# A change to a kernel

A Trainium2 kernel in raw Bass. Each change is traced through the code before it is run; then its result is given, and at the end why.

## The inputs

From the reference program:

~~~python
kernel_name = 'mk_flamingo_gated_d1_seqx_r4_7a1491'
~~~

The reference program's inputs, by name, type and shape:

~~~text
x: float32 [16, 112, 256]
ctx_1024: float32 [16, 375, 256]
mask_Bx1xSxS2_if1: int32 [16, 1, 112, 375]
g_xattn: float32 [1]
g_ffn: float32 [1]
L0_xattn_Wq: float32 [256, 256]
L0_xattn_bq: float32 [256]
L0_xattn_Wo: float32 [256, 256]
L0_xattn_bo: float32 [256]
L0_ffn_rhs: float32 [256, 256]
~~~

## The kernel

This version passes the check below. Parts that the changes do not touch are left out, as marked.

~~~python
from contextlib import ExitStack
import concourse.bass as bass
from concourse import mybir
F32 = mybir.dt.float32
BF16 = mybir.dt.bfloat16
I32 = mybir.dt.int32
ALU = mybir.AluOpType
ACT = mybir.ActivationFunctionType
AX_X = mybir.AxisListType.X
MASKED = -(2.0 ** 100)
ROUND = 1.5 * 2.0 ** 23
INT8_MAX = 127.0
LN_EPS = 1e-5
AMAX_FLOOR = 1e-12
LOWEST = -3.0e38
HI, MID, LO = 0, 1, 2
Q_PARTS = (HI, HI, HI, MID, MID, LO)
K_PARTS = (HI, MID, LO, HI, MID, HI)
def flamingo_gated_block(nc, x, ctx_t, mask, g_xattn, g_ffn, wq_t, bq, wo_t, bo, rhs_t, out):
    NB, S, D = x.shape
    KEYS = mask.shape[2]
    P = 128
    DC = D // P
    H = 16
    DK = D // H
    HH = H // 2
    KPAD = 384
    KC = KPAD // P
    CHUNK = [min(P, KEYS - c * P) for c in range(KC)]
    G = 4
    NG = H // G
    UNITS = NG * KC
    TERMS = DK * len(Q_PARTS)
    STACK = TERMS + 3
    VW = DK + 1
    NR, NT, NP_ = 3, 2, 4
    MB = 4
    assert NB % MB == 0 and NB % 2 == 0
    with ExitStack() as stack_:
        def sb(name, shape, dt=F32):
            return stack_.enter_context(nc.sbuf_tensor(name, shape, dt))
        def bank(name):
            return stack_.enter_context(nc.psum_tensor(name, [P, 512], F32))
        def sem(name):
            return stack_.enter_context(nc.semaphore(name))
# ... lines 46 to 53 left out
        bo_row = sb("bo_row", [S, D])
        gates = sb("gates", [S, 2])
        tanh_g = sb("tanh_g", [S, 2])
# ... lines 57 to 64 left out
        scale_row = sb("scale_row", [S, D])
        minus_half = sb("minus_half", [S, 1])
        minus_one = sb("minus_one", [S, 1])
        x_sb = sb("x_sb", [S, 2, 2, D])
        x_bo = sb("x_bo", [S, 6, D])
        ctx_sb = sb("ctx_sb", [P, 2, DC, KEYS])
        mask_sb = sb("mask_sb", [S, 2, MB, KEYS], I32)
        penalty = sb("penalty", [S, NB, KPAD], BF16)
        masked_any = sb("masked_any", [S, NB])
        masked_row = sb("masked_row", [S, 1])
        masked_min = sb("masked_min", [1, 1])
        masked_flag = sb("masked_flag", [1, 1], I32)
        stats1 = sb("stats1", [S, 6])
# ... lines 78 to 87 left out
        k_part = sb("k_part", [P, 2, 3, DC, 2, KPAD], BF16)
        q_stack = sb("q_stack", [P, 2, H, 2, S], BF16)
        k_stack = sb("k_stack", [P, 2, H, 2, KPAD], BF16)
        v_ones = sb("v_ones", [P, 4, KC, H, VW])
        masked_scores = sb("masked_scores", [S, NR, KEYS], BF16)
        row_max = sb("row_max", [S, 2, H])
        m_rest = sb("m_rest", [S, HH])
        m_part = sb("m_part", [S, 2, 3, HH], BF16)
        m_t = sb("m_t", [3 * HH, 2, S], BF16)
        p_t = sb("p_t", [P, NP_, G * S])
        o_t = sb("o_t", [P, NG * S])
        inv_sum = sb("inv_sum", [S, H])
        attn = sb("attn", [S, D])
# ... lines 101 to 115 left out
        q_int_t = sb("q_int_t", [P, DC, S], BF16)
        ffn = sb("ffn", [S, D])
        final = sb("final", [S, 2, 2, D])
        rows_ps = [bank(f"rows_ps{i}") for i in range(NR)]
        st_ps = [bank(f"st_ps{i}") for i in range(NT)]
        o_ps = bank("o_ps")
        job_ps = [bank(f"job_ps{i}") for i in range(2)]
        s_wq = sem("wq_loaded")
        s_weights = sem("weights_loaded")
        s_ident = sem("ident_ready")
        s_const = sem("constants_ready")
        s_ones = sem("ones_rows_landed")
        s_bias = sem("scaled_bias_ready")
        s_tanh = sem("tanh_ready")
        s_bo = sem("gated_bo_ready")
        s_rhs = sem("rhs_quantised")
        s_rhs_t = sem("rhs_transposed")
        s_diag = sem("scale_diag_ready")
        s_scale = sem("scale_broadcast")
        s_setup = sem("setup_banks_read")
        s_x = [sem(f"x_loaded{i}") for i in range(2)]
        s_ctx = [sem(f"ctx_loaded{i}") for i in range(2)]
        s_mask = [sem(f"mask_loaded{i}") for i in range(2)]
        s_kst = [[sem(f"k_stack_landed{a}{i}") for i in range(2)] for a in range(DC)]
        s_qst = [[sem(f"q_stack_landed{a}{i}") for i in range(2)] for a in range(DC)]
        s_mrow = [[sem(f"max_rows_landed{a}{i}") for i in range(2)] for a in range(DC)]
        s_any = sem("masked_any_ready")
        s_any_t = sem("masked_any_transposed")
        s_flag = sem("masked_flag_ready")
# ... lines 145 to 149 left out
        s_pen = sem("penalty_ready")
# ... lines 151 to 153 left out
        s_max = sem("row_max_ready")
        s_mpart = sem("max_parts_ready")
        s_st = sem("scores_t_ready")
# ... lines 157 to 169 left out
        JOBS = {
            0: [("k0", 4)], 1: [("m1", 0)], 2: [("xt", 4), ("q8", -2)], 3: [("ot", -1)], 4: [("qp", 4)],
            5: [("nt", -1), ("ff", -2)], 6: [("k1", 4)], 7: [], 8: [("m0", 1), ("wo", -1)],
            9: [("v0", 3)], 10: [("v1", 3)], 11: [("v2", 3)],
        }
        PERIODS = range(-5, NB + 2)
        MASK_PERIODS = (-5, -4, -3, -2)
        ROW_HEADS = (1, 2, 1, 2, 1, 1, 1, 2, 1, 2, 1, 1)
        KINDS = [k for u in range(UNITS) for k, _ in JOBS[u]]
        s_job = {k: sem(f"job_{k}_ready") for k in KINDS}
        s_read = {k: sem(f"job_{k}_read") for k in KINDS}
        order = [(k, t + lag) for t in PERIODS for u in range(UNITS) for k, lag in JOBS[u]
                 if 0 <= t + lag < NB]
        job_at = {job: i for i, job in enumerate(order)}
        def job_bank(kind, b):
            return job_ps[job_at[(kind, b)] % 2]
        def has(b):
            return 0 <= b < NB
        def heads_in(u):
            return range(sum(ROW_HEADS[:u]), sum(ROW_HEADS[:u + 1]))
        def stacked(eng, landed, j, blocks):
            for a in range(DC):
                eng.wait_ge(landed[a][j % 2], 16 * blocks * (j // 2 + 1))
        block = stack_.enter_context(nc.Block())
        @block.sync
        def _(sp):
            def load_x(j):
                if j >= 2:
                    sp.wait_ge(s_y, 2 * (j - 1))
                    sp.wait_ge(s_xbo, 2 * (j - 1))
                sp.dma_start(x_sb[:, j % 2, :, :], x[2 * j:2 * j + 2].rearrange("b s d -> s b d")
                             ).then_inc(s_x[j % 2], 16)
            def load_ctx(b):
                if b >= 2:
                    sp.wait_ge(s_job["k1"], b - 1)
                sp.dma_start(ctx_sb[:, b % 2, :, :], ctx_t[b]).then_inc(s_ctx[b % 2], 16)
            def load_masks(i):
                if i >= 2:
                    sp.wait_ge(s_pen, i - 1)
                sp.dma_start(mask_sb[:, i % 2, :, :], mask[MB * i:MB * (i + 1)].rearrange("b s k -> s b k")
                             ).then_inc(s_mask[i % 2], 16)
            def fill_stacks(j, a):
                for parts, src, dst, landed, ready in ((K_PARTS, k_part, k_stack, s_kst, (s_khi, s_kmid, s_klo)),
                                                       (Q_PARTS, q_part, q_stack, s_qst, (s_qhi, s_qmid, s_qlo))):
                    for part in (HI, MID, LO):
                        sp.wait_ge(ready[part], 2 * j + 2)
                        for i in [i for i, p in enumerate(parts) if p == part]:
                            sp.dma_start(
                                dst[DK * i:DK * (i + 1), j % 2, HH * a:HH * (a + 1), :, :
                                    ].rearrange("d h b n -> d (h b n)"),
                                src[:, j % 2, part, a, :, :].rearrange("p b n -> p (b n)")
                            ).then_inc(landed[a][j % 2], 16)
            load_x(0)
            load_ctx(0)
            sp.dma_start(wq_sb[:], wq_t).then_inc(s_wq, 16)
            sp.dma_start(bq_sb[:], bq).then_inc(s_wq, 16)
            load_ctx(1)
            load_masks(0)
            load_x(1)
            for dst, src in ((wo_sb, wo_t), (rhs_sb, rhs_t)):
                sp.dma_start(dst[:], src).then_inc(s_weights, 16)
            sp.dma_start(bo_row[:], bo.partition_broadcast(S)).then_inc(s_weights, 16)
            sp.dma_start(gates[:, 0:1], g_xattn.partition_broadcast(S)).then_inc(s_weights, 16)
            sp.dma_start(gates[:, 1:2], g_ffn.partition_broadcast(S)).then_inc(s_weights, 16)
            load_masks(1)
            for t in PERIODS:
                if t % 2 == 0 and 2 <= (t + 6) // 2 < NB // 2:
                    load_x((t + 6) // 2)
                if 2 <= t + 5 < NB:
                    load_ctx(t + 5)
                if t in (-3, -2) and MB * (t + 5) < NB:
                    load_masks(t + 5)
                if t % 2 == 0 and has(t + 2):
                    j = (t + 2) // 2
                    if j == 0:
                        sp.wait_ge(s_const, 3)
                        for i in range(TERMS, STACK):
                            sp.dma_start(k_stack[i:i + 1, :, :, :, :].rearrange("p j h b n -> p (j h b n)"),
                                         ones_bf[:, :]).then_inc(s_ones, 16)
                    if j >= 2:
                        sp.wait_ge(s_st, 2 * UNITS * (j - 1))
                    for a in range(DC):
                        fill_stacks(j, a)
                b = t - 2
                if b == NB - 2:
                    sp.wait_ge(s_final, b + 1)
                    sp.dma_start(out[b], final[:, b // 2 % 2, 0, :]).then_inc(s_out[b // 2 % 2], 16)
                elif b == NB - 1:
                    sp.wait_ge(s_final, b + 1)
                    sp.dma_start(out[b], final[:, b // 2 % 2, 1, :]).then_inc(s_out[b // 2 % 2], 16)
                elif has(b) and b % 2 == 1:
                    sp.wait_ge(s_final, b + 1)
                    sp.dma_start(out[b - 1:b + 1].rearrange("b s d -> s b d"), final[:, b // 2 % 2, :, :]
                                 ).then_inc(s_out[b // 2 % 2], 16)
            stores = [16 * len(range(i, NB // 2, 2)) for i in range(2)]
            stores[(NB // 2 - 1) % 2] += 16
            for i in range(2):
                sp.wait_ge(s_out[i], stores[i])
        @block.tensor
        def _(pe):
            def bank_free(kind, b):
                i = job_at[(kind, b)]
                if i >= 2:
                    k, bb = order[i - 2]
                    pe.wait_ge(s_read[k], bb + 1)
            def mm(out_, lhs_t, rhs, start=True, stop=True):
                return nc.tensor.matmul(out_, lhs_t, rhs, start=start, stop=stop, skip_group_check=True)
            def k_projection(b, a):
                pe.wait_ge(s_ctx[b % 2], 16 * (b // 2 + 1))
                for c in range(DC):
                    ins = mm(job_bank(f"k{a}", b)[:, 0:KEYS], wq_sb[:, c, a * P:(a + 1) * P],
                             ctx_sb[:, b % 2, c, :], c == 0, c == DC - 1)
                return ins
            def v_transpose(b, c):
                pe.wait_ge(s_read["k1"], b + 1)
                for a in range(DC):
                    ins = nc.tensor.transpose(job_bank(f"v{c}", b)[0:CHUNK[c], a * P:(a + 1) * P],
                                              k32[:, b % 2, a, c * P:c * P + CHUNK[c]], ident[:, :])
                return ins
            def y_transpose(b):
                pe.wait_ge(s_y, b + 1)
                for c in range(DC):
                    ins = nc.tensor.transpose(job_bank("xt", b)[:, c * S:(c + 1) * S],
                                              y_sb[:, c * P:(c + 1) * P], ident[0:S, 0:S])
                return ins
# ... lines 295 to 301 left out
            def max_transpose(b, a):
                pe.wait_ge(s_mpart, 2 * b + a + 1)
                return nc.tensor.transpose(job_bank(f"m{a}", b)[0:3 * HH, 0:S // 2].bitcast(BF16),
                                           m_part[:, a, :, :].rearrange("q n h -> q (n h)"),
                                           ident_bf[0:S, 0:S])
            def o_transpose(b):
                pe.wait_ge(s_o, b + 1)
                for g in range(NG):
                    ins = nc.tensor.transpose(job_bank("ot", b)[0:S, g * P:(g + 1) * P],
                                              o_t[:, g * S:(g + 1) * S], ident[:, :])
                return ins
# ... lines 313 to 318 left out
            def out_projection(b):
                pe.wait_ge(s_read["nt"], b + 1)
                for c in range(DC):
                    ins = mm(job_bank("wo", b)[0:S, 0:D], attn_t[:, c, :], wo_sb[:, c, :], c == 0, c == DC - 1)
                return ins
# ... lines 324 to 330 left out
            def ffn_product(b):
                pe.wait_ge(s_read["q8"], b + 1)
                for c in range(DC):
                    ins = mm(job_bank("ff", b)[0:S, 0:D], q_int_t[:, c, :], rhs_q[:, c, :], c == 0, c == DC - 1)
                return ins
# ... lines 336 to 380 left out
            def ffn_weight():
                pe.wait_ge(s_rhs, 1)
                for c in range(DC):
                    for a in range(DC):
                        ins = nc.tensor.transpose(
                            rows_ps[0][:, (c * D + a * P) // 2:(c * D + (a + 1) * P) // 2].bitcast(BF16),
                            rhs_qt[:, a, c * P:(c + 1) * P], ident_bf[:, :])
                ins.then_inc(s_rhs_t, 1)
                pe.wait_ge(s_diag, 1)
                for a in range(DC):
                    ins = mm(rows_ps[1][0:S, a * P:(a + 1) * P], ones[:, 0:S], scale_diag[:, a, :])
                ins.then_inc(s_scale, 1)
                pe.wait_ge(s_setup, 2)
            def mask_flag():
                pe.wait_ge(s_any, 1)
                nc.tensor.transpose(rows_ps[0][0:1, 0:S], masked_row[:, :], ident[0:S, 0:S]).then_inc(s_any_t, 1)
                pe.wait_ge(s_flag, 1)
                return pe.value_load(masked_flag[0:1, 0:1], min_val=0, max_val=1)
            def period(t, masked):
                for u in range(UNITS):
# ... lines 401 to 406 left out
                    for kind, lag in JOBS[u]:
                        if has(t + lag):
                            bank_free(kind, t + lag)
                            run[kind](t + lag).then_inc(s_job[kind], 1)
                    if 0 <= n - 1 < UNITS * NB:
                        pv(n - 1)
            pe.wait_ge(s_wq, 32)
            pe.wait_ge(s_ident, 2)
            for t in PERIODS:
                if t == -2:
                    ffn_weight()
                if t == -1:
                    pe.wait_ge(s_ones, 48)
                    pe.wait_ge(s_const, 3)
                    any_masked = mask_flag()
                if -1 <= t < NB:
                    with pe.If(any_masked):
                        period(t, True)
# ... lines 425 to 429 left out
        def _(act):
            step = [0]
            def settle(ins):
                step[0] += 1
                ins.then_inc(s_act, 1)
                act.wait_ge(s_act, step[0])
# ... lines 436 to 470 left out
            def q_copy(b):
# ... lines 472 to 474 left out
                for a in range(DC):
                    ins = nc.scalar.activation(q32[:, a, :], job_bank("qp", b)[:, a * S:(a + 1) * S],
                                               ACT.Identity, bias=bq_scaled[:, a:a + 1], scale=DK ** -0.5)
                ins.then_inc(s_read["qp"], 1)
                act.wait_ge(s_read["qp"], b + 1)
                if b >= 4:
                    stacked(act, s_qst, b // 2 - 2, len(Q_PARTS))
                nc.scalar.copy(q_part[:, b // 2 % 2, HI, :, b % 2, :], q32[:, :, :]).then_inc(s_qhi, 1)
            def max_copy(b, a):
                act.wait_ge(s_job[f"m{a}"], b + 1)
                if b >= 1:
                    act.wait_ge(s_mrow[a][(b - 1) % 2], 16 * ((b - 1) // 2 + 1))
                nc.scalar.copy(m_t[:, a, :], job_bank(f"m{a}", b)[0:3 * HH, 0:S // 2].bitcast(BF16)
                               ).then_inc(s_read[f"m{a}"], 1)
                act.wait_ge(s_read[f"m{a}"], b + 1)
                if b >= 4:
                    act.wait_ge(s_st, UNITS * (b - 3))
                act.dma_start(q_stack[TERMS:STACK, b // 2 % 2, HH * a:HH * (a + 1), b % 2, :],
                              m_t[:, a, :]).then_inc(s_mrow[a][b % 2], 16)
            def o_copy(b):
                act.wait_ge(s_pv, UNITS * (b + 1))
                if b >= 1:
                    act.wait_ge(s_job["ot"], b)
                nc.scalar.copy(o_t[:, :], o_ps[:, 0:NG * S]).then_inc(s_o, 1)
            def attn_copy(b):
                act.wait_ge(s_job["nt"], b + 1)
                if b >= 1:
                    act.wait_ge(s_job["wo"], b)
                nc.scalar.copy(attn_t[:, :, :].rearrange("p c q -> p (c q)"),
                               job_bank("nt", b)[:, 0:DC * S]).then_inc(s_read["nt"], 1)
            def q_int_make(b):
                act.wait_ge(s_qround, b + 1)
                if b >= 1:
                    act.wait_ge(s_job["q8"], b)
                nc.scalar.activation(q_int[:, :], q_round[:, :], ACT.Copy, bias=-ROUND).then_inc(s_qint, 1)
            def q_int_copy(b):
                act.wait_ge(s_job["q8"], b + 1)
                if b >= 1:
                    act.wait_ge(s_job["ff"], b)
                nc.scalar.copy(q_int_t[:, :, :].rearrange("p c q -> p (c q)"),
                               job_bank("q8", b)[:, 0:DC * S // 2].bitcast(BF16)).then_inc(s_read["q8"], 1)
            act.wait_ge(s_wq, 32)
            nc.scalar.mul(bq_scaled[:, :], bq_sb[:, :], DK ** -0.5).then_inc(s_bias, 1)
            act.wait_ge(s_bias, 1)
            act.wait_ge(s_weights, 16 * 5)
            nc.scalar.activation(tanh_g[:, :], gates[:, :], ACT.Tanh).then_inc(s_tanh, 1)
            for t in PERIODS:
                for u in range(UNITS):
                    n = UNITS * t + u
                    if u == 1 and has(t - 1):
                        o_copy(t - 1)
                    if 0 <= n < UNITS * NB:
                        exp(n)
# ... lines 528 to 552 left out
        def _(dve):
            step = [0]
            def settle(ins):
                step[0] += 1
                ins.then_inc(s_dve, 1)
                dve.wait_ge(s_dve, step[0])
            def max_of_row(b, h):
                r = H * b + h
                dve.wait_ge(s_rows, r + 1)
                if h == 0:
                    dve.wait_ge(s_pen, b // MB + 1)
                    if b >= 2:
                        dve.wait_ge(s_mpart, 2 * (b - 1))
                nc.vector.tensor_tensor_reduce(
                    out=masked_scores[:, r % NR, :], in0=rows_ps[r % NR][0:S, 0:KEYS],
                    in1=penalty[:, b, 0:KEYS], scale=1.0, scalar=LOWEST, op0=ALU.add, op1=ALU.max,
                    accum_out=row_max[:, b % 2, h:h + 1]).then_inc(s_max, 1)
            def split_max(b, a):
                m = row_max[:, b % 2, HH * a:HH * (a + 1)]
                dve.wait_ge(s_max, H * b + HH * (a + 1))
                if b >= 1:
                    dve.wait_ge(s_job[f"m{a}"], b)
                settle(nc.vector.tensor_scalar(m_part[:, a, HI, :], m, -1.0, None, ALU.mult))
                settle(nc.vector.scalar_tensor_tensor(out=m_rest[:, :], in0=m, scalar=-1.0,
                                                      in1=m_part[:, a, HI, :], op0=ALU.mult, op1=ALU.subtract))
                settle(nc.vector.tensor_copy(m_part[:, a, MID, :], m_rest[:, :]))
                ins = nc.vector.tensor_tensor(m_part[:, a, LO, :], m_rest[:, :], m_part[:, a, MID, :],
                                              ALU.subtract)
                ins.then_inc(s_mpart, 1)
                dve.wait_ge(s_mpart, 2 * b + a + 1)
            def k_mid(b):
                dve.wait_ge(s_krest, b + 1)
                if b >= 4:
                    stacked(dve, s_kst, b // 2 - 2, len(K_PARTS))
                nc.vector.tensor_copy(k_part[:, b // 2 % 2, MID, :, b % 2, 0:KEYS], k_rest[:, :, :]).then_inc(s_kmid, 1)
            def q_mid(b):
                dve.wait_ge(s_qrest, b + 1)
                if b >= 4:
                    stacked(dve, s_qst, b // 2 - 2, len(Q_PARTS))
                nc.vector.tensor_copy(q_part[:, b // 2 % 2, MID, :, b % 2, :], q_rest[:, :, :]).then_inc(s_qmid, 1)
            def x_statistics(b):
                dve.wait_ge(s_x[b // 2 % 2], 16 * (b // 4 + 1))
                settle(nc.vector.bn_stats(stats1[:, :], x_sb[:, b // 2 % 2, b % 2, :]))
                if b >= 1:
                    dve.wait_ge(s_rstd1, b)
                    dve.wait_ge(s_y, b)
                nc.vector.bn_aggr(mv1[:, :], stats1[:, :]).then_inc(s_stats1, 1)
            def normalise(b):
                dve.wait_ge(s_stats1, b + 1)
                dve.wait_ge(s_rstd1, b + 1)
                if b >= 1:
                    dve.wait_ge(s_job["xt"], b)
                nc.vector.tensor_scalar(y_sb[:, :], x_sb[:, b // 2 % 2, b % 2, :], mv1[:, 0:1], rstd1[:, 0:1],
                                        ALU.subtract, ALU.mult).then_inc(s_y, 1)
            def make_penalties(i):
                bs = slice(MB * i, MB * (i + 1))
                dve.wait_ge(s_mask[i % 2], 16 * (i // 2 + 1))
                nc.vector.tensor_scalar(penalty[:, bs, 0:KEYS], mask_sb[:, i % 2, :, :], 0.0, MASKED,
                                        ALU.is_equal, ALU.mult).then_inc(s_pen, 1)
                dve.wait_ge(s_pen, i + 1)
                settle(nc.vector.tensor_reduce(masked_any[:, bs], penalty[:, bs, 0:KEYS], AX_X, ALU.min))
            def mask_flag():
                nc.vector.tensor_reduce(masked_row[:, :], masked_any[:, :], AX_X, ALU.min).then_inc(s_any, 1)
                dve.wait_ge(s_any_t, 1)
                settle(nc.vector.tensor_reduce(masked_min[:, :], rows_ps[0][0:1, 0:S], AX_X, ALU.min))
                nc.vector.tensor_scalar(masked_flag[:, :], masked_min[:, :], 0.0, None,
                                        ALU.is_lt).then_inc(s_flag, 1)
            def divide_by_sum(b):
                dve.wait_ge(s_job["ot"], b + 1)
                o = job_bank("ot", b)[0:S, :].rearrange("q (h w) -> q h w", h=H)
                settle(nc.vector.reciprocal(inv_sum[:, :], o[:, :, DK]))
                if b >= 1:
                    dve.wait_ge(s_job["nt"], b)
                ins = nc.vector.tensor_tensor(attn[:, :].rearrange("q (h d) -> q h d", h=H), o[:, :, 0:DK],
                                              inv_sum[:, :].unsqueeze(2).to_broadcast([S, H, DK]), ALU.mult)
                ins.then_inc(s_read["ot"], 1)
                dve.wait_ge(s_read["ot"], b + 1)
            def gated_residual(b):
                dve.wait_ge(s_job["wo"], b + 1)
                dve.wait_ge(s_xbo, b + 1)
                if b >= 2:
                    dve.wait_ge(s_final, b - 1)
                nc.vector.scalar_tensor_tensor(out=x1[:, b % 2, :], in0=job_bank("wo", b)[0:S, 0:D],
                                               scalar=tanh_g[:, 0:1], in1=x_bo[:, b % 6, :],
                                               op0=ALU.mult, op1=ALU.add).then_inc(s_read["wo"], 1)
                dve.wait_ge(s_read["wo"], b + 1)
                settle(nc.vector.bn_stats(stats2[:, :], x1[:, b % 2, :]))
            def centre(b):
                if b >= 1:
                    dve.wait_ge(s_toint, b)
                nc.vector.bn_aggr(mv2[:, :], stats2[:, :]).then_inc(s_stats2, 1)
                dve.wait_ge(s_stats2, b + 1)
                settle(nc.vector.tensor_scalar(centred[:, :], x1[:, b % 2, :], mv2[:, 0:1], None, ALU.subtract))
                nc.vector.tensor_reduce(amax[:, :], centred[:, :], AX_X, ALU.max,
                                        apply_absolute_value=True).then_inc(s_amax, 1)
            def round_rows(b):
                dve.wait_ge(s_toint, b + 1)
                settle(nc.vector.tensor_scalar(q_low[:, :], centred[:, :], to_int[:, 0:1], INT8_MAX,
                                               ALU.mult, ALU.min))
                if b >= 1:
                    dve.wait_ge(s_qint, b)
                nc.vector.tensor_scalar(q_round[:, :], q_low[:, :], -INT8_MAX, ROUND,
                                        ALU.max, ALU.add).then_inc(s_qround, 1)
            def ffn_scale(b):
                dve.wait_ge(s_job["ff"], b + 1)
                dve.wait_ge(s_toint, b + 1)
                if b >= 1:
                    dve.wait_ge(s_final, b)
                nc.vector.scalar_tensor_tensor(out=ffn[:, :], in0=job_bank("ff", b)[0:S, 0:D],
                                               scalar=row_scale[:, b % 2:b % 2 + 1], in1=scale_row[:, :],
                                               op0=ALU.mult, op1=ALU.mult).then_inc(s_read["ff"], 1)
            def ffn_weight():
                dve.wait_ge(s_weights, 16 * 5)
                settle(nc.vector.tensor_reduce(rhs_amax[:, :], rhs_sb[:, :, :], AX_X, ALU.max,
                                               apply_absolute_value=True))
                settle(nc.vector.tensor_scalar(rhs_scale[:, :], rhs_amax[:, :], AMAX_FLOOR, 1.0 / INT8_MAX,
                                               ALU.max, ALU.mult))
                settle(nc.vector.reciprocal(rhs_inv[:, :], rhs_scale[:, :]))
                for a in range(DC):
                    ins = nc.vector.tensor_scalar(rhs_round[:, a, :], rhs_sb[:, a, :], rhs_inv[:, a:a + 1],
                                                  INT8_MAX, ALU.mult, ALU.min)
                settle(ins)
                settle(nc.vector.tensor_scalar(rhs_sb[:, :, :], rhs_round[:, :, :], -INT8_MAX, ROUND,
                                               ALU.max, ALU.add))
                nc.vector.tensor_scalar(rhs_qt[:, :, :], rhs_sb[:, :, :], -ROUND, None, ALU.add).then_inc(s_rhs, 1)
                dve.wait_ge(s_ident, 2)
                for a in range(DC):
                    ins = nc.vector.tensor_scalar(scale_diag[:, a, :], ident[:, :], rhs_scale[:, a:a + 1], None,
                                                  ALU.mult)
                ins.then_inc(s_diag, 1)
            def ffn_weight_rows():
                dve.wait_ge(s_rhs_t, 1)
                nc.vector.tensor_copy(rhs_q[:, :, :].rearrange("p c n -> p (c n)"),
                                      rows_ps[0][:, 0:DC * D // 2].bitcast(BF16)).then_inc(s_setup, 1)
                dve.wait_ge(s_scale, 1)
                dve.wait_ge(s_tanh, 1)
                nc.vector.tensor_scalar(scale_row[:, :], rows_ps[1][0:S, 0:D], tanh_g[:, 1:2], None,
                                        ALU.mult).then_inc(s_setup, 1)
                dve.wait_ge(s_setup, 2)
            nc.vector.memset(o_ps[:, :], 0.0).then_inc(s_const, 1)
            nc.vector.memset(v_ones[:, :, :, :, :], 1.0).then_inc(s_const, 1)
            for t in PERIODS:
                if t == -4:
                    dve.wait_ge(s_weights, 16 * 5)
                    dve.wait_ge(s_tanh, 1)
                    nc.vector.tensor_scalar(bo_row[:, :], bo_row[:, :], tanh_g[:, 0:1], None,
                                            ALU.mult).then_inc(s_bo, 1)
                if t == -3:
                    ffn_weight()
                if t == -2:
                    ffn_weight_rows()
                if t == -1:
                    mask_flag()
                for u in range(UNITS):
                    heads = list(heads_in(u)) if has(t + 1) else []
                    if heads:
                        max_of_row(t + 1, heads[0])
                    if u == 0 and has(t):
                        split_max(t, 1)
                    for h in heads[1:]:
                        max_of_row(t + 1, h)
                    if u == 0 and has(t - 2):
                        round_rows(t - 2)
                    if u == 4 and has(t - 1):
                        divide_by_sum(t - 1)
                    if u == 6 and has(t + 1):
                        split_max(t + 1, 0)
                    if u == 6 and has(t + 4):
                        q_mid(t + 4)
                    if u == 6 and has(t - 2):
                        ffn_scale(t - 2)
                    if u == 7 and has(t + 5):
                        x_statistics(t + 5)
                    if u == 9 and has(t + 4):
                        k_mid(t + 4)
                    if u == 9 and has(t - 1):
                        gated_residual(t - 1)
                    if u == 10 and has(t - 1):
                        centre(t - 1)
                    if u == 10 and t in MASK_PERIODS:
                        for i in range(NB // MB):
                            if MASK_PERIODS[i * len(MASK_PERIODS) // (NB // MB)] == t:
                                make_penalties(i)
                    if u == 11 and has(t + 5):
                        normalise(t + 5)
        @block.gpsimd
        def _(pool):
            step = [0]
            def settle(ins):
                step[0] += 1
                ins.then_inc(s_pool, 1)
                pool.wait_ge(s_pool, step[0])
            def k_rest_of(b):
                pool.wait_ge(s_khi, b + 1)
                if b >= 1:
                    pool.wait_ge(s_kmid, b)
                    pool.wait_ge(s_klo, b)
                nc.gpsimd.tensor_tensor(k_rest[:, :, :], k32[:, b % 2, :, :], k_part[:, b // 2 % 2, HI, :, b % 2, 0:KEYS],
                                        ALU.subtract).then_inc(s_krest, 1)
            def k_low(b):
                pool.wait_ge(s_krest, b + 1)
                pool.wait_ge(s_kmid, b + 1)
                nc.gpsimd.tensor_tensor(k_part[:, b // 2 % 2, LO, :, b % 2, 0:KEYS], k_rest[:, :, :],
                                        k_part[:, b // 2 % 2, MID, :, b % 2, 0:KEYS], ALU.subtract).then_inc(s_klo, 1)
            def q_rest_of(b):
                pool.wait_ge(s_qhi, b + 1)
                if b >= 1:
                    pool.wait_ge(s_qmid, b)
                    pool.wait_ge(s_qlo, b)
                nc.gpsimd.tensor_tensor(q_rest[:, :, :], q32[:, :, :], q_part[:, b // 2 % 2, HI, :, b % 2, :],
                                        ALU.subtract).then_inc(s_qrest, 1)
            def q_low_of(b):
                pool.wait_ge(s_qrest, b + 1)
                pool.wait_ge(s_qmid, b + 1)
                nc.gpsimd.tensor_tensor(q_part[:, b // 2 % 2, LO, :, b % 2, :], q_rest[:, :, :], q_part[:, b // 2 % 2, MID, :, b % 2, :],
                                        ALU.subtract).then_inc(s_qlo, 1)
            def add_bo(b):
                pool.wait_ge(s_bo, 1)
                pool.wait_ge(s_x[b // 2 % 2], 16 * (b // 4 + 1))
                if b >= 6:
                    pool.wait_ge(s_read["wo"], b - 5)
                nc.gpsimd.tensor_tensor(x_bo[:, b % 6, :], x_sb[:, b // 2 % 2, b % 2, :], bo_row[:, :],
                                        ALU.add).then_inc(s_xbo, 1)
            def rstd_of_x(b):
                pool.wait_ge(s_stats1, b + 1)
                if b >= 1:
                    pool.wait_ge(s_y, b)
                settle(nc.gpsimd.tensor_scalar(var1[:, :], mv1[:, 1:2], LN_EPS, 1.0, ALU.add, ALU.mult))
                nc.gpsimd.tensor_tensor(rstd1[:, :], var1[:, :], minus_half[:, :], ALU.pow).then_inc(s_rstd1, 1)
            def quant_scale(b):
                pool.wait_ge(s_stats2, b + 1)
                settle(nc.gpsimd.tensor_scalar(var2[:, :], mv2[:, 1:2], LN_EPS, 1.0, ALU.add, ALU.mult))
                settle(nc.gpsimd.tensor_tensor(rstd2[:, :], var2[:, :], minus_half[:, :], ALU.pow))
                pool.wait_ge(s_amax, b + 1)
                settle(nc.gpsimd.tensor_scalar(amax_n[:, :], amax[:, :], rstd2[:, 0:1], AMAX_FLOOR,
                                               ALU.mult, ALU.max))
                if b >= 2:
                    pool.wait_ge(s_read["ff"], b - 1)
                settle(nc.gpsimd.tensor_scalar(row_scale[:, b % 2:b % 2 + 1], amax_n[:, :], 1.0 / INT8_MAX, 1.0,
                                               ALU.mult, ALU.mult))
                settle(nc.gpsimd.tensor_tensor(inv_scale[:, :], row_scale[:, b % 2:b % 2 + 1], minus_one[:, :],
                                               ALU.pow))
                if b >= 1:
                    pool.wait_ge(s_qround, b)
                nc.gpsimd.tensor_tensor(to_int[:, :], inv_scale[:, :], rstd2[:, :], ALU.mult).then_inc(s_toint, 1)
# ... lines 798 to 805 left out
            nc.gpsimd.affine_select(out=ident[:, :], in_=ident[:, :], compare_op=ALU.not_equal, fill=1.0,
                                    base=0, pattern=[[-1, P]], channel_multiplier=1).then_inc(s_ident, 1)
            pool.wait_ge(s_ident, 1)
            nc.gpsimd.tensor_copy(ident_bf[:, :], ident[:, :]).then_inc(s_ident, 1)
            settle(nc.gpsimd.memset(minus_half[:, :], -0.5))
            settle(nc.gpsimd.memset(ones_bf[:, :], 1.0))
            settle(nc.gpsimd.memset(minus_one[:, :], -1.0))
            settle(nc.gpsimd.memset(k_part[:, :, :, :, :, KEYS:KPAD].rearrange("p j n a b k -> p (j n a b) k"), 0.0))
            pool.wait_ge(s_ident, 2)
            nc.gpsimd.memset(penalty[:, :, KEYS:KPAD], 0.0).then_inc(s_const, 1)
            for t in PERIODS:
                for u in range(UNITS):
                    if u == 5 and has(t + 4):
                        q_rest_of(t + 4)
                    if u == 7 and has(t + 4):
                        q_low_of(t + 4)
                    if u == 7 and has(t - 2):
                        add_up(t - 2)
                    if u == 8 and has(t + 4):
                        k_rest_of(t + 4)
                    if u == 8 and has(t + 5):
                        rstd_of_x(t + 5)
                    if u == 10 and has(t + 4):
                        k_low(t + 4)
                    if u == 11 and has(t - 1):
                        quant_scale(t - 1)
                    if u == 11 and has(t + 4):
                        add_bo(t + 4)
def kernel(x, ctx_1024, mask_Bx1xSxS2_if1, g_xattn, g_ffn, L0_xattn_Wq, L0_xattn_bq, L0_xattn_Wo, L0_xattn_bo,
           L0_ffn_rhs):
    import numpy as _np
    import concourse.bacc as _bacc
    from concourse import mybir as _mybir
    from concourse.bass_utils import run_bass_kernel_spmd as _run
    nb, s, d = x.shape
    keys = ctx_1024.shape[1]
    c, heads = d // 128, 16
    dk, hh = d // heads, heads // (d // 128)
    def rows_first(w):
        return w.reshape(c, 128, w.shape[1]).transpose(1, 0, 2)
    wq_t = _np.asarray(L0_xattn_Wq).reshape(c, hh, dk, d).transpose(3, 0, 2, 1).reshape(d, d)
    bq = _np.asarray(L0_xattn_bq).reshape(c, hh, dk).transpose(2, 1, 0).reshape(128, c)
    arrays = {
        "x_in": _np.asarray(x),
        "ctx_t_in": _np.asarray(ctx_1024).reshape(nb, keys, c, 128).transpose(0, 3, 2, 1),
        "mask_in": _np.asarray(mask_Bx1xSxS2_if1).reshape(nb, s, keys),
        "g_xattn_in": _np.asarray(g_xattn),
        "g_ffn_in": _np.asarray(g_ffn),
        "wq_t_in": rows_first(wq_t),
        "bq_in": bq,
        "wo_t_in": rows_first(_np.asarray(L0_xattn_Wo).T),
        "bo_in": _np.asarray(L0_xattn_bo),
        "rhs_t_in": rows_first(_np.asarray(L0_ffn_rhs).T),
    }
    arrays = {k: _np.ascontiguousarray(v) for k, v in arrays.items()}
    nc = _bacc.Bacc("TRN2", target_bir_lowering=False, num_devices=1)
    args = [nc.dram_tensor(k, v.shape, _mybir.dt.from_np(v.dtype), kind="ExternalInput").ap()
            for k, v in arrays.items()]
    out = nc.dram_tensor("out_dram", (nb, s, d), _mybir.dt.float32, kind="ExternalOutput").ap()
    flamingo_gated_block(nc, *args, out)
    r = _run(nc, [arrays], core_ids=[0])
    return r.results[0]["out_dram"]
~~~

## The check

Each version is built for the chip and then run in the instruction-level simulator with its race detector on. The run must end, and the outputs must be finite and agree with the reference within bounds. A version can fail by a data race, a semaphore race, a deadlock, NaN or inf, wrong values, a read of memory that it has not written, or a refusal by the build. The simulator fills memory that was never written with NaN and refuses most reads of bytes that still belong to an earlier tile.

## Change 1, to the kernel above

~~~diff
--- before.py
+++ after.py
@@ -33,7 +33,7 @@
     TERMS = DK * len(Q_PARTS)
     STACK = TERMS + 3
     VW = DK + 1
-    NR, NT, NP_ = 3, 2, 4
+    NR, NT, NJ, NP_ = 3, 2, 2, 4
     MB = 4
     assert NB % MB == 0 and NB % 2 == 0
     with ExitStack() as stack_:
@@ -68,7 +68,7 @@
         x_sb = sb("x_sb", [S, 2, 2, D])
         x_bo = sb("x_bo", [S, 6, D])
         ctx_sb = sb("ctx_sb", [P, 2, DC, KEYS])
-        mask_sb = sb("mask_sb", [S, 2, MB, KEYS], I32)
+        mask_sb = sb("mask_sb", [S, NB, KEYS], I32)
         penalty = sb("penalty", [S, NB, KPAD], BF16)
         masked_any = sb("masked_any", [S, NB])
         masked_row = sb("masked_row", [S, 1])
@@ -91,6 +91,7 @@
         v_ones = sb("v_ones", [P, 4, KC, H, VW])
         masked_scores = sb("masked_scores", [S, NR, KEYS], BF16)
         row_max = sb("row_max", [S, 2, H])
+        minus_max = sb("minus_max", [S, HH])
         m_rest = sb("m_rest", [S, HH])
         m_part = sb("m_part", [S, 2, 3, HH], BF16)
         m_t = sb("m_t", [3 * HH, 2, S], BF16)
@@ -119,9 +120,10 @@
         rows_ps = [bank(f"rows_ps{i}") for i in range(NR)]
         st_ps = [bank(f"st_ps{i}") for i in range(NT)]
         o_ps = bank("o_ps")
-        job_ps = [bank(f"job_ps{i}") for i in range(2)]
+        job_ps = [bank(f"job_ps{i}") for i in range(NJ)]
         s_wq = sem("wq_loaded")
         s_weights = sem("weights_loaded")
+        s_gates = sem("gates_loaded")
         s_ident = sem("ident_ready")
         s_const = sem("constants_ready")
         s_ones = sem("ones_rows_landed")
@@ -135,7 +137,7 @@
         s_setup = sem("setup_banks_read")
         s_x = [sem(f"x_loaded{i}") for i in range(2)]
         s_ctx = [sem(f"ctx_loaded{i}") for i in range(2)]
-        s_mask = [sem(f"mask_loaded{i}") for i in range(2)]
+        s_mask = [sem(f"mask_loaded{i}") for i in range(NB // MB)]
         s_kst = [[sem(f"k_stack_landed{a}{i}") for i in range(2)] for a in range(DC)]
         s_qst = [[sem(f"q_stack_landed{a}{i}") for i in range(2)] for a in range(DC)]
         s_mrow = [[sem(f"max_rows_landed{a}{i}") for i in range(2)] for a in range(DC)]
@@ -173,7 +175,7 @@
             9: [("v0", 3)], 10: [("v1", 3)], 11: [("v2", 3)],
         }
         PERIODS = range(-5, NB + 2)
-        MASK_PERIODS = (-5, -4, -3, -2)
+        MASK_PERIODS = (-3, -2, -2, -2)
         ROW_HEADS = (1, 2, 1, 2, 1, 1, 1, 2, 1, 2, 1, 1)
         KINDS = [k for u in range(UNITS) for k, _ in JOBS[u]]
         s_job = {k: sem(f"job_{k}_ready") for k in KINDS}
@@ -182,7 +184,7 @@
                  if 0 <= t + lag < NB]
         job_at = {job: i for i, job in enumerate(order)}
         def job_bank(kind, b):
-            return job_ps[job_at[(kind, b)] % 2]
+            return job_ps[job_at[(kind, b)] % NJ]
         def has(b):
             return 0 <= b < NB
         def heads_in(u):
@@ -204,10 +206,8 @@
                     sp.wait_ge(s_job["k1"], b - 1)
                 sp.dma_start(ctx_sb[:, b % 2, :, :], ctx_t[b]).then_inc(s_ctx[b % 2], 16)
             def load_masks(i):
-                if i >= 2:
-                    sp.wait_ge(s_pen, i - 1)
-                sp.dma_start(mask_sb[:, i % 2, :, :], mask[MB * i:MB * (i + 1)].rearrange("b s k -> s b k")
-                             ).then_inc(s_mask[i % 2], 16)
+                sp.dma_start(mask_sb[:, MB * i:MB * (i + 1), :], mask[MB * i:MB * (i + 1)].rearrange("b s k -> s b k")
+                             ).then_inc(s_mask[i], 16)
             def fill_stacks(j, a):
                 for parts, src, dst, landed, ready in ((K_PARTS, k_part, k_stack, s_kst, (s_khi, s_kmid, s_klo)),
                                                        (Q_PARTS, q_part, q_stack, s_qst, (s_qhi, s_qmid, s_qlo))):
@@ -219,26 +219,31 @@
                                     ].rearrange("d h b n -> d (h b n)"),
                                 src[:, j % 2, part, a, :, :].rearrange("p b n -> p (b n)")
                             ).then_inc(landed[a][j % 2], 16)
+            def max_rows(b, a):
+                sp.wait_ge(s_read[f"m{a}"], b + 1)
+                if b >= 4:
+                    sp.wait_ge(s_st, UNITS * (b - 3))
+                sp.dma_start(q_stack[TERMS:STACK, b // 2 % 2, HH * a:HH * (a + 1), b % 2, :],
+                             m_t[:, a, :]).then_inc(s_mrow[a][b % 2], 16)
             load_x(0)
             load_ctx(0)
             sp.dma_start(wq_sb[:], wq_t).then_inc(s_wq, 16)
             sp.dma_start(bq_sb[:], bq).then_inc(s_wq, 16)
             load_ctx(1)
+            sp.dma_start(gates[:, 0:1], g_xattn.partition_broadcast(S)).then_inc(s_gates, 16)
+            sp.dma_start(gates[:, 1:2], g_ffn.partition_broadcast(S)).then_inc(s_gates, 16)
+            sp.dma_start(bo_row[:], bo.partition_broadcast(S)).then_inc(s_gates, 16)
             load_masks(0)
-            load_x(1)
             for dst, src in ((wo_sb, wo_t), (rhs_sb, rhs_t)):
                 sp.dma_start(dst[:], src).then_inc(s_weights, 16)
-            sp.dma_start(bo_row[:], bo.partition_broadcast(S)).then_inc(s_weights, 16)
-            sp.dma_start(gates[:, 0:1], g_xattn.partition_broadcast(S)).then_inc(s_weights, 16)
-            sp.dma_start(gates[:, 1:2], g_ffn.partition_broadcast(S)).then_inc(s_weights, 16)
-            load_masks(1)
+            load_x(1)
+            for i in range(1, NB // MB):
+                load_masks(i)
             for t in PERIODS:
                 if t % 2 == 0 and 2 <= (t + 6) // 2 < NB // 2:
                     load_x((t + 6) // 2)
                 if 2 <= t + 5 < NB:
                     load_ctx(t + 5)
-                if t in (-3, -2) and MB * (t + 5) < NB:
-                    load_masks(t + 5)
                 if t % 2 == 0 and has(t + 2):
                     j = (t + 2) // 2
                     if j == 0:
@@ -248,8 +253,15 @@
                                          ones_bf[:, :]).then_inc(s_ones, 16)
                     if j >= 2:
                         sp.wait_ge(s_st, 2 * UNITS * (j - 1))
-                    for a in range(DC):
-                        fill_stacks(j, a)
+                filling = t % 2 == 0 and has(t + 2)
+                if has(t):
+                    max_rows(t, 1)
+                if filling:
+                    fill_stacks((t + 2) // 2, 0)
+                if has(t + 1):
+                    max_rows(t + 1, 0)
+                if filling:
+                    fill_stacks((t + 2) // 2, 1)
                 b = t - 2
                 if b == NB - 2:
                     sp.wait_ge(s_final, b + 1)
@@ -269,8 +281,8 @@
         def _(pe):
             def bank_free(kind, b):
                 i = job_at[(kind, b)]
-                if i >= 2:
-                    k, bb = order[i - 2]
+                if i >= NJ:
+                    k, bb = order[i - NJ]
                     pe.wait_ge(s_read[k], bb + 1)
             def mm(out_, lhs_t, rhs, start=True, stop=True):
                 return nc.tensor.matmul(out_, lhs_t, rhs, start=start, stop=stop, skip_group_check=True)
@@ -413,9 +425,8 @@
             pe.wait_ge(s_wq, 32)
             pe.wait_ge(s_ident, 2)
             for t in PERIODS:
-                if t == -2:
+                if t == -1:
                     ffn_weight()
-                if t == -1:
                     pe.wait_ge(s_ones, 48)
                     pe.wait_ge(s_const, 3)
                     any_masked = mask_flag()
@@ -486,11 +497,6 @@
                     act.wait_ge(s_mrow[a][(b - 1) % 2], 16 * ((b - 1) // 2 + 1))
                 nc.scalar.copy(m_t[:, a, :], job_bank(f"m{a}", b)[0:3 * HH, 0:S // 2].bitcast(BF16)
                                ).then_inc(s_read[f"m{a}"], 1)
-                act.wait_ge(s_read[f"m{a}"], b + 1)
-                if b >= 4:
-                    act.wait_ge(s_st, UNITS * (b - 3))
-                act.dma_start(q_stack[TERMS:STACK, b // 2 % 2, HH * a:HH * (a + 1), b % 2, :],
-                              m_t[:, a, :]).then_inc(s_mrow[a][b % 2], 16)
             def o_copy(b):
                 act.wait_ge(s_pv, UNITS * (b + 1))
                 if b >= 1:
@@ -516,8 +522,10 @@
             act.wait_ge(s_wq, 32)
             nc.scalar.mul(bq_scaled[:, :], bq_sb[:, :], DK ** -0.5).then_inc(s_bias, 1)
             act.wait_ge(s_bias, 1)
-            act.wait_ge(s_weights, 16 * 5)
+            act.wait_ge(s_gates, 16 * 3)
             nc.scalar.activation(tanh_g[:, :], gates[:, :], ACT.Tanh).then_inc(s_tanh, 1)
+            act.wait_ge(s_tanh, 1)
+            nc.scalar.activation(bo_row[:, :], bo_row[:, :], ACT.Copy, scale=tanh_g[:, 0:1]).then_inc(s_bo, 1)
             for t in PERIODS:
                 for u in range(UNITS):
                     n = UNITS * t + u
@@ -567,19 +575,6 @@
                     out=masked_scores[:, r % NR, :], in0=rows_ps[r % NR][0:S, 0:KEYS],
                     in1=penalty[:, b, 0:KEYS], scale=1.0, scalar=LOWEST, op0=ALU.add, op1=ALU.max,
                     accum_out=row_max[:, b % 2, h:h + 1]).then_inc(s_max, 1)
-            def split_max(b, a):
-                m = row_max[:, b % 2, HH * a:HH * (a + 1)]
-                dve.wait_ge(s_max, H * b + HH * (a + 1))
-                if b >= 1:
-                    dve.wait_ge(s_job[f"m{a}"], b)
-                settle(nc.vector.tensor_scalar(m_part[:, a, HI, :], m, -1.0, None, ALU.mult))
-                settle(nc.vector.scalar_tensor_tensor(out=m_rest[:, :], in0=m, scalar=-1.0,
-                                                      in1=m_part[:, a, HI, :], op0=ALU.mult, op1=ALU.subtract))
-                settle(nc.vector.tensor_copy(m_part[:, a, MID, :], m_rest[:, :]))
-                ins = nc.vector.tensor_tensor(m_part[:, a, LO, :], m_rest[:, :], m_part[:, a, MID, :],
-                                              ALU.subtract)
-                ins.then_inc(s_mpart, 1)
-                dve.wait_ge(s_mpart, 2 * b + a + 1)
             def k_mid(b):
                 dve.wait_ge(s_krest, b + 1)
                 if b >= 4:
@@ -606,8 +601,8 @@
                                         ALU.subtract, ALU.mult).then_inc(s_y, 1)
             def make_penalties(i):
                 bs = slice(MB * i, MB * (i + 1))
-                dve.wait_ge(s_mask[i % 2], 16 * (i // 2 + 1))
-                nc.vector.tensor_scalar(penalty[:, bs, 0:KEYS], mask_sb[:, i % 2, :, :], 0.0, MASKED,
+                dve.wait_ge(s_mask[i], 16)
+                nc.vector.tensor_scalar(penalty[:, bs, 0:KEYS], mask_sb[:, bs, :], 0.0, MASKED,
                                         ALU.is_equal, ALU.mult).then_inc(s_pen, 1)
                 dve.wait_ge(s_pen, i + 1)
                 settle(nc.vector.tensor_reduce(masked_any[:, bs], penalty[:, bs, 0:KEYS], AX_X, ALU.min))
@@ -662,7 +657,7 @@
                                                scalar=row_scale[:, b % 2:b % 2 + 1], in1=scale_row[:, :],
                                                op0=ALU.mult, op1=ALU.mult).then_inc(s_read["ff"], 1)
             def ffn_weight():
-                dve.wait_ge(s_weights, 16 * 5)
+                dve.wait_ge(s_weights, 16 * 2)
                 settle(nc.vector.tensor_reduce(rhs_amax[:, :], rhs_sb[:, :, :], AX_X, ALU.max,
                                                apply_absolute_value=True))
                 settle(nc.vector.tensor_scalar(rhs_scale[:, :], rhs_amax[:, :], AMAX_FLOOR, 1.0 / INT8_MAX,
@@ -692,31 +687,23 @@
             nc.vector.memset(o_ps[:, :], 0.0).then_inc(s_const, 1)
             nc.vector.memset(v_ones[:, :, :, :, :], 1.0).then_inc(s_const, 1)
             for t in PERIODS:
-                if t == -4:
-                    dve.wait_ge(s_weights, 16 * 5)
-                    dve.wait_ge(s_tanh, 1)
-                    nc.vector.tensor_scalar(bo_row[:, :], bo_row[:, :], tanh_g[:, 0:1], None,
-                                            ALU.mult).then_inc(s_bo, 1)
-                if t == -3:
+                if t == -2:
                     ffn_weight()
-                if t == -2:
+                if t == -1:
                     ffn_weight_rows()
-                if t == -1:
                     mask_flag()
                 for u in range(UNITS):
                     heads = list(heads_in(u)) if has(t + 1) else []
+                    if u == 9 and has(t - 1):
+                        gated_residual(t - 1)
                     if heads:
                         max_of_row(t + 1, heads[0])
-                    if u == 0 and has(t):
-                        split_max(t, 1)
                     for h in heads[1:]:
                         max_of_row(t + 1, h)
                     if u == 0 and has(t - 2):
                         round_rows(t - 2)
                     if u == 4 and has(t - 1):
                         divide_by_sum(t - 1)
-                    if u == 6 and has(t + 1):
-                        split_max(t + 1, 0)
                     if u == 6 and has(t + 4):
                         q_mid(t + 4)
                     if u == 6 and has(t - 2):
@@ -725,13 +712,11 @@
                         x_statistics(t + 5)
                     if u == 9 and has(t + 4):
                         k_mid(t + 4)
-                    if u == 9 and has(t - 1):
-                        gated_residual(t - 1)
                     if u == 10 and has(t - 1):
                         centre(t - 1)
                     if u == 10 and t in MASK_PERIODS:
                         for i in range(NB // MB):
-                            if MASK_PERIODS[i * len(MASK_PERIODS) // (NB // MB)] == t:
+                            if MASK_PERIODS[i] == t:
                                 make_penalties(i)
                     if u == 11 and has(t + 5):
                         normalise(t + 5)
@@ -766,6 +751,18 @@
                 pool.wait_ge(s_qmid, b + 1)
                 nc.gpsimd.tensor_tensor(q_part[:, b // 2 % 2, LO, :, b % 2, :], q_rest[:, :, :], q_part[:, b // 2 % 2, MID, :, b % 2, :],
                                         ALU.subtract).then_inc(s_qlo, 1)
+            def split_max(b, a):
+                pool.wait_ge(s_max, H * b + HH * (a + 1))
+                settle(nc.gpsimd.tensor_scalar(minus_max[:, :], row_max[:, b % 2, HH * a:HH * (a + 1)],
+                                               -1.0, 1.0, ALU.mult, ALU.mult))
+                if b >= 1:
+                    pool.wait_ge(s_job[f"m{a}"], b)
+                settle(nc.gpsimd.tensor_copy(m_part[:, a, HI, :], minus_max[:, :]))
+                settle(nc.gpsimd.tensor_tensor(m_rest[:, :], minus_max[:, :], m_part[:, a, HI, :], ALU.subtract))
+                settle(nc.gpsimd.tensor_copy(m_part[:, a, MID, :], m_rest[:, :]))
+                nc.gpsimd.tensor_tensor(m_part[:, a, LO, :], m_rest[:, :], m_part[:, a, MID, :],
+                                        ALU.subtract).then_inc(s_mpart, 1)
+                pool.wait_ge(s_mpart, 2 * b + a + 1)
             def add_bo(b):
                 pool.wait_ge(s_bo, 1)
                 pool.wait_ge(s_x[b // 2 % 2], 16 * (b // 4 + 1))
@@ -815,8 +812,14 @@
             nc.gpsimd.memset(penalty[:, :, KEYS:KPAD], 0.0).then_inc(s_const, 1)
             for t in PERIODS:
                 for u in range(UNITS):
+                    if u == 0 and has(t):
+                        split_max(t, 1)
+                    if u == 1 and has(t + 4):
+                        add_bo(t + 4)
                     if u == 5 and has(t + 4):
                         q_rest_of(t + 4)
+                    if u == 6 and has(t + 1):
+                        split_max(t + 1, 0)
                     if u == 7 and has(t + 4):
                         q_low_of(t + 4)
                     if u == 7 and has(t - 2):
@@ -829,8 +832,6 @@
                         k_low(t + 4)
                     if u == 11 and has(t - 1):
                         quant_scale(t - 1)
-                    if u == 11 and has(t + 4):
-                        add_bo(t + 4)
 def kernel(x, ctx_1024, mask_Bx1xSxS2_if1, g_xattn, g_ffn, L0_xattn_Wq, L0_xattn_bq, L0_xattn_Wo, L0_xattn_bo,
            L0_ffn_rhs):
     import numpy as _np
~~~

### Trace

1. The hunks, in order.
- `NJ = 2` replaces the literal 2 in `job_ps`, `job_bank` and `bank_free`.
- `mask_sb` becomes `[S, NB, KEYS]`, and `s_mask` has one semaphore per load.
- New names: `minus_max`, `s_gates`.
- `MASK_PERIODS` becomes (-3, -2, -2, -2), indexed directly by i.
- The q_stack max-row DMA moves from `act` to `sp` (`max_rows`), one call before and one between the two halves of `fill_stacks`.
- Gate and bo loads signal `s_gates`; `s_weights` keeps two loads.
- PE `ffn_weight` moves to t=-1; the DVE halves move to t=-2 and t=-1.
- The bo_row scaling moves from DVE to ACT.
- `split_max` moves from DVE to Pool.
- `gated_residual` goes ahead of the heads at u=9, and `add_bo` moves from u=11 to u=1.

2. Job banks. NJ=2 gives the same `% NJ`, `i >= NJ` and `order[i - NJ]`. Nothing changes.

3. Masks. Four period entries fit NB//MB up to 4, which the old loads of i=2 and i=3 suggest (NB=16). Load i writes batches 4i..4i+3 and posts 16 on `s_mask[i]`; `make_penalties(i)` waits `s_mask[i], 16`. There is no slot reuse, so dropping the `s_pen` wait exposes nothing. At t=-3 i=0 runs, at t=-2 i=1, 2, 3, so `s_pen` counts 1 to 4 in order. Batch 0 rows are reduced at t=-1 behind `s_pen >= 1`, and `mask_flag` reads masked_any after every settled reduction.

4. Space. With NB=16, mask_sb grows from 32·KEYS to 64·KEYS bytes, about 8 to 12 KiB per partition. Several declarations are left out, so the total cannot be formed. The largest visible buffers are k_stack 49152, k_part 18432, q_stack 14336, v_ones 13056 and penalty 12288 bytes. `ones_bf` need not be one wide row: `fill_stacks` already pairs a [128, 768] source with a [16, 6144] destination. A residual risk stays.

5. Gates and bo. Three DMAs post 48 on `s_gates`, and ACT waits 48, so all of them have landed. tanh posts `s_tanh`, ACT waits on it, then scales bo_row in place with `scale=tanh_g[:, 0:1]`; a per-partition pointer scale on an ACTIVATE is stated in the Trainium skill's ScalarE page. Pool waits `s_bo, 1` before its first bo_row read. DVE used to wait `s_tanh` at t=-4; does gated_residual lose its cover? `ffn_weight_rows` waits `s_tanh, 1` at t=-1, while the first gated_residual is at t=1.

6. Weights. Two DMAs give 32 and `ffn_weight` waits `16 * 2`. No printed line still waits for 80. PE reads wo_sb after `s_read["nt"]`, whose chain runs through DVE's attn, after that DVE wait.

7. Setup move. DVE at t=-2 makes rhs_qt and scale_diag without needing PE's new work. PE at t=-1 transposes into rows_ps[0], posts `s_rhs_t`, writes rows_ps[1] and waits `s_setup, 2`. DVE at t=-1 copies both out, then calls mask_flag. PE's mask_flag transposes into rows_ps[0] only after `s_setup`. Do batch-0 rows already occupy that bank? The earlier version wrote it in mask_flag at t=-1 too, and batch-0 maxima start at t=-1. rhs_q is first used at t=2.

8. split_max on Pool. Calls run (0,0) at t=-1 u=6, (0,1) at t=0 u=0, (1,0) at t=0 u=6, so `s_mpart` counts 1, 2, 3, matching 2b+a+1. The wait on `s_max` of 16b+8(a+1) covers the heads read. ROW_HEADS sums to 8 by u=5, so the u=6 call waits only on DVE work from u<=5. m_part is rewritten after `s_job[m{a}] >= b`. minus_max and m_rest are written before being read, each step settled, and the final LO is covered by the closing `s_mpart` wait. DVE rewrites row_max slot b%2 behind `s_mpart >= 2(b-1)`, which includes batch b-2. All operands are SBUF, legal on GpSimd. The values are bf16(-m), its remainder, then the second remainder, as before.

9. Settles lost on DVE. Does another DVE pair lean on them? stats1 is protected by normalise's `s_stats1`, stats2 by centre's `s_stats2`, and inv_sum by `s_read["ot"]`. q_low is protected by `s_toint`, which Pool posts after `s_qround`, and amax likewise. masked_scores[r % 3] is rewritten after `s_rows`, whose PE side must free the same bank through s_max; row_scores is left out, but that chain already carried eight heads between settles.

10. max_rows on SP. At t=-1 SP issues (0,0). At t=0 it issues (0,1), fill(1,0), (1,0), fill(1,1). At t=6 it issues (6,1), fill(4,0), (7,0), fill(4,1). Each waits `s_read[m{a}] >= b+1`, so m_t is written; for b=6 it waits `s_st >= 36`, so batches 0 to 2 are done, including batch 2, which shares the slot. ACT overwrites m_t only after `s_mrow[a][(b-1)%2]` is full, so two DMAs never fill one count together. The rows 96..98 stay disjoint from the fill's 0..95. The last SP call is (NB-1, 1) at t=NB-1.

11. Can SP's longer blocking close a cycle? In period t, `max_rows(t,1)` needs m1 at u=1; that needs Pool u=0 and the rows of batch t from period t-1. fill(j,·) needs parts of batch t+3, made in period t-1. `max_rows(t+1,0)` needs m0 at u=8; PE reaches it through qp at u=4, whose ACT wait on `stacked` refers to block t//2, filled at period t-2 or t-3. Block (t+2)/2 is first used by rows in period t+1, and m1's row data are for heads 8..15 in period t. Top-of-period waits (k1 and s_xbo to t+4) refer to period t-1. The store waits on add_up at u=7. scores_t, row_scores and exp are left out; nothing printed points backwards.

12. gated_residual before the heads at u=9. It waits on wo at PE u=8. By then DVE has reduced rows 0..11, so PE can issue up to row 14 in three banks without it. v1 needs the wo read, later at u=10. No cycle.

13. add_bo at u=1. Batch t+4 at period t waits `s_read["wo"] >= t-1`, batch t-2, read at period t-1 u=9. x_bo's six slots match. For t=0, x batch 4 was loaded at SP t=-2. load_x at t waits `s_xbo >= t+4`, reached at period t-1 u=1.

14. Weighing. No fault was found. The riskiest new access is SP's DMA of m_t into q_stack, closed by `sp.wait_ge(s_read[f"m{a}"], b + 1)` and `sp.wait_ge(s_st, UNITS * (b - 3))`, with ACT's retained `s_mrow` wait. The remaining doubts are the mask_sb growth and the left-out bodies. The forecast is a pass.

Verdict before the run: it passes the check (chance of passing: 85 in 100).

### Result

The version passed the check.

## Why change 1 passed

A near version deadlocked:

~~~text
DeadlockException: Deadlock detected!
simulate(): machine quiescent with 11 timeline(s) still parked — deadlock:
  Core 0: PL waits for DVE, DVE waits for PL.
  The program has branches, so an instruction said to be still to come may never run.
  Core 0: PL is stuck at I-10224 (EventSemaphore, just before kernel.py:773): gated_bo_ready (Sem107) is 0 and must be >= 1. DVE I-8918 (TensorScalarPtr, kernel.py:690) would add 1, but comes 8 instructions after I-8903, where DVE is stuck.
[cut]
~~~

From that version to this one (the hunks that bear on the fault; 2 others are left out):

~~~diff
--- before.py
+++ after.py
@@ -230,10 +231,10 @@
             sp.dma_start(bq_sb[:], bq).then_inc(s_wq, 16)
             load_ctx(1)
+            sp.dma_start(gates[:, 0:1], g_xattn.partition_broadcast(S)).then_inc(s_gates, 16)
+            sp.dma_start(gates[:, 1:2], g_ffn.partition_broadcast(S)).then_inc(s_gates, 16)
+            sp.dma_start(bo_row[:], bo.partition_broadcast(S)).then_inc(s_gates, 16)
             load_masks(0)
             for dst, src in ((wo_sb, wo_t), (rhs_sb, rhs_t)):
                 sp.dma_start(dst[:], src).then_inc(s_weights, 16)
-            sp.dma_start(bo_row[:], bo.partition_broadcast(S)).then_inc(s_weights, 16)
-            sp.dma_start(gates[:, 0:1], g_xattn.partition_broadcast(S)).then_inc(s_weights, 16)
-            sp.dma_start(gates[:, 1:2], g_ffn.partition_broadcast(S)).then_inc(s_weights, 16)
             load_x(1)
             for i in range(1, NB // MB):
@@ -522,6 +523,8 @@
             nc.scalar.mul(bq_scaled[:, :], bq_sb[:, :], DK ** -0.5).then_inc(s_bias, 1)
             act.wait_ge(s_bias, 1)
-            act.wait_ge(s_weights, 16 * 5)
+            act.wait_ge(s_gates, 16 * 3)
             nc.scalar.activation(tanh_g[:, :], gates[:, :], ACT.Tanh).then_inc(s_tanh, 1)
+            act.wait_ge(s_tanh, 1)
+            nc.scalar.activation(bo_row[:, :], bo_row[:, :], ACT.Copy, scale=tanh_g[:, 0:1]).then_inc(s_bo, 1)
             for t in PERIODS:
                 for u in range(UNITS):
@@ -685,9 +688,4 @@
             nc.vector.memset(v_ones[:, :, :, :, :], 1.0).then_inc(s_const, 1)
             for t in PERIODS:
-                if t == -3:
-                    dve.wait_ge(s_weights, 16 * 5)
-                    dve.wait_ge(s_tanh, 1)
-                    nc.vector.tensor_scalar(bo_row[:, :], bo_row[:, :], tanh_g[:, 0:1], None,
-                                            ALU.mult).then_inc(s_bo, 1)
                 if t == -2:
                     ffn_weight()
~~~

The rule comes from the code: each engine runs its own stream in order, so a producer that comes after a wait on its consumer never runs if the consumer posts that count only behind its own wait for the producer. The riskiest place is `add_bo`, moved to `u == 1`. Its first call is at t=-4 for batch 0, where Pool stops at `pool.wait_ge(s_bo, 1)`. Pool's `q_rest_of(0)` at u=5, `rstd_of_x(1)` at u=8 and `k_rest_of(0)` at u=8 all follow that wait.

In the near version DVE posts `s_bo` only at the start of t=-3. Before that, at t=-4, it must pass `q_mid(0)`, whose `dve.wait_ge(s_qrest, b + 1)` needs Pool's `q_rest_of(0)`. The message names PL stuck on `gated_bo_ready` at 0 and DVE I-8918 as the increment, 8 instructions after I-8903. It does not name DVE's wait; `q_mid(0)` is likely.

In this version ACT posts `s_bo` with `nc.scalar.activation(bo_row[:, :], ..., scale=tanh_g[:, 0:1])` before its period loop. It needs only `s_wq`, its own `s_bias` and `s_tanh`, and `s_gates`. SP issues those loads before its loop with no wait in front, so nothing there depends on Pool or DVE. In the original kernel DVE scaled at the start of t=-4 and Pool waited at u=11 of it.

On a chip. No chip run of this version is shown, and a pass in the simulator leaves that open.

The trace in hindsight. The forecast was right. No single step decided it. Step 5 showed that ACT's chain needs only loads and its own work, but used `s_bo` as data ordering. Step 13 tested `add_bo` at t=0, and step 11 looked for cycles through SP. None ran t=-4, the only period where the early Pool wait could close a cycle.

Step 4 is false in "The largest visible buffers are": by its own 64·KEYS, with KEYS above 256, the new `mask_sb` exceeds 16384 bytes, more than `v_ones` at 13056 and `penalty` at 12288.

Steps 9 and 11 rested partly on left-out bodies. The pass settles the space doubt.

To carry over. When a wait is moved earlier in one engine's period loop, walk the first period in which it fires and check that its producer does not sit behind work that this same engine issues after the wait.
